# A change to a kernel

A Trainium2 kernel in raw Bass. Each change is traced through the code before it is run; then its result is given, and at the end why.

## The reference

~~~python
import numpy as np
import jax
import jax.numpy as jnp
def _softmax(x, axis=-1):
    return jax.nn.softmax(x, axis=axis)
def _gelu(x):
    return jax.nn.gelu(x, approximate=True)
def _silu(x):
    return jax.nn.silu(x)
def _sigmoid(x):
    return jax.nn.sigmoid(x)
def _layernorm(x, axis=-1, eps=1e-05):
    m = jnp.mean(x, axis=axis, keepdims=True)
    v = jnp.var(x, axis=axis, keepdims=True)
    return (x - m) / jnp.sqrt(v + eps)
def _scatter_add(tgt, idx, src, axis=0):
    return tgt.at[idx].add(src)
def _segment_sum(src, seg, n):
    return jax.ops.segment_sum(src, seg, n)
kernel_name = 'mk_rec_standalone_d1_rec_r8_d40e78'
def setup_inputs(seed: int=0):
    np.random.seed(seed)
    _w = jnp.asarray
    def _rec_inputs():
        import jax
        import jax.numpy as jnp
        _rk = jax.random.key(seed)
        r_inputs = -0.000612844 + 1.00049 * jax.random.normal(jax.random.fold_in(_rk, 1), (512, 50, 32), jnp.float32)
        return r_inputs
    r_inputs = _rec_inputs()
    def _L0_rec_setup():
        import jax, jax.numpy as jnp
        import numpy as np
        key = jax.random.key(seed)
        k1, k2 = jax.random.split(key)
        B, F, E = (256, 50, 32)
        inputs = jax.random.normal(k1, (B, F, E), dtype=jnp.float32)
        limit = np.sqrt(6.0 / (E + E)).astype(np.float32)
        bilinear_kernel = jax.random.uniform(k2, (F, E, E), dtype=jnp.float32, minval=-limit, maxval=limit)
        return {'inputs': inputs, 'bilinear_kernel': bilinear_kernel, 'field_size': F, 'embedding_size': E}
    _L0_rec_all = _L0_rec_setup()
    _L0_rec_in = {k: v for k, v in _L0_rec_all.items() if k in ('bilinear_kernel',)}
    del _L0_rec_all
    return {'r_inputs': r_inputs, 'L0_rec_bilinear_kernel': _L0_rec_in['bilinear_kernel']}
def reference(r_inputs, L0_rec_bilinear_kernel):
    import jax
    import jax.numpy as jnp
    def _L0_rec_ref(inputs, bilinear_kernel, field_size, embedding_size):
        import jax, jax.numpy as jnp
        import numpy as np
        x = jnp.reshape(inputs, (-1, field_size, embedding_size))
        proj = jnp.einsum('bfe,feg->bfg', x, bilinear_kernel)
        out = proj[:, :, None, :] * x[:, None, :, :]
        B = x.shape[0]
        return out.reshape(B, field_size * field_size, embedding_size)
    y = _L0_rec_ref(r_inputs, L0_rec_bilinear_kernel, 50, 32)
    return y
_drawn_inputs = setup_inputs
def setup_inputs(seed=0):
    import zlib
    import numpy as np
    out = dict(_drawn_inputs(seed))
    spreads = {}
    factors = {}
    for name, (base, spread) in spreads.items():
        noise = np.random.default_rng([zlib.crc32(name.encode()), seed]).standard_normal(out[name].shape)
        drawn = base * np.exp(spread * noise) if base else spread * noise
        out[name] = jnp.asarray(drawn.astype(out[name].dtype))
    for name, factor in factors.items():
        out[name] = (out[name] * factor).astype(out[name].dtype)
    return out
~~~

## The kernel

This version passes the check below.

~~~python
import concourse.bass as bass
from concourse import mybir
from contextlib import ExitStack
P = 128
RING = 27
LOTS = [1, 3] + [4] * 49
BANKS = 6
IN_FLIGHT = 8
CHUNKS = [1, 1, 1, 1, 2, 2, 2, 2, 2, 3, 3, 3, 4,
          4, 5, 5, 6, 7] + [9] * 16 + [2]
def spans(counts):
    at = 0
    for n in counts:
        yield at, at + n
        at += n
def field_products_kernel(nc: bass.Bass, x: bass.AP, w: bass.AP, out: bass.AP):
    fp32 = mybir.dt.float32
    ALU = mybir.AluOpType
    B, F, E = x.shape
    TILES = B // P
    ROW = F * E
    FIELDS = TILES * F
    HEAD = ROW // 2
    lots = list(spans(LOTS))
    chunks = list(spans(CHUNKS))
    assert TILES * P == B and lots[-1][1] == FIELDS and chunks[-1][1] == FIELDS
    assert all(a // RING == (b - 1) // RING for a, b in chunks)
    cuts = sorted({a for a, _ in lots} | {a for a, _ in chunks} | set(range(0, FIELDS, F)) | {FIELDS})
    pieces = list(zip(cuts, cuts[1:]))
    pieces_until = {b: k + 1 for k, (_, b) in enumerate(pieces)}
    lot_of = [n for n, (a, b) in enumerate(lots) for _ in range(a, b)]
    chunk_of = [c for c, (a, b) in enumerate(chunks) for _ in range(a, b)]
    def times_stored(c):
        return 16 * (c // IN_FLIGHT + 1)
    x_rows = x.rearrange("(p t) f e -> p (t f e)", p=P)
    w_rows = w.rearrange("f e g -> e f g")
    out_rows = out.rearrange("(p t) q e -> p (t q e)", p=P)
    with ExitStack() as ctx:
        def sb(name, shape):
            return ctx.enter_context(nc.sbuf_tensor(name, shape, fp32, align_bytes=256))
        def ps(name, shape):
            return ctx.enter_context(nc.psum_tensor(name, shape, fp32))
        def sem(name):
            return ctx.enter_context(nc.semaphore(name))
        ring = sb("ring", [P, RING * ROW])
        x_sb = sb("x_sb", [P, TILES * ROW])
        w_sb = sb("w_sb", [E, ROW])
        ident = sb("ident", [P, P])
        xT = sb("xT", [E, 2 * 4 * P])
        xT_ps = ps("xT_ps", [E, 2 * 512])
        proj_ps = ps("proj_ps", [P, BANKS * 512])
        x_head_loaded = sem("x_head_loaded")
        x_tile_loaded = sem("x_tile_loaded")
        x_loaded = sem("x_loaded")
        w_head_loaded = sem("w_head_loaded")
        w_loaded = sem("w_loaded")
        ident_zero = sem("ident_zero")
        ident_ready = sem("ident_ready")
        transposed = sem("transposed")
        xT_ready = sem("xT_ready")
        projected = sem("projected")
        filled = sem("filled")
        stored = [sem(f"stored{s}") for s in range(IN_FLIGHT)]
        w_fields = w_sb[:, :].rearrange("e (f g) -> e f g", g=E)
        with nc.Block() as block:
            @block.sync
            def _(sp):
                sp.dma_start(x_sb[:, 0:HEAD], x_rows[:, 0:HEAD]).then_inc(x_head_loaded, 16)
                sp.dma_start(x_sb[:, HEAD:ROW], x_rows[:, HEAD:ROW]).then_inc(x_tile_loaded, 16)
                sp.dma_start(w_fields[:, 4:F, :], w_rows[:, 4:F, :]).then_inc(w_loaded, 16)
                sp.dma_start(x_sb[:, ROW:TILES * ROW], x_rows[:, ROW:TILES * ROW]).then_inc(x_loaded, 16)
                for c, (a, b) in enumerate(chunks):
                    if c >= IN_FLIGHT:
                        sp.wait_ge(stored[c % IN_FLIGHT], times_stored(c - IN_FLIGHT))
                    sp.wait_ge(filled, pieces_until[b])
                    slot = a % RING
                    sp.dma_start(out_rows[:, a * ROW:b * ROW],
                                 ring[:, slot * ROW:(slot + b - a) * ROW]).then_inc(stored[c % IN_FLIGHT], 16)
                for c in range(len(chunks) - IN_FLIGHT, len(chunks)):
                    sp.wait_ge(stored[c % IN_FLIGHT], times_stored(c))
            @block.gpsimd
            def _(pool):
                nc.gpsimd.memset(ident[:, :], 0.0).then_inc(ident_zero, 1)
                pool.wait_ge(ident_zero, 1)
                nc.gpsimd.affine_select(out=ident[:, :], in_=ident[:, :], compare_op=ALU.not_equal, fill=1.0,
                                        base=0, pattern=[[-1, P]], channel_multiplier=1).then_inc(ident_ready, 1)
            @block.vector
            def _(dve):
                dve.wait_ge(x_head_loaded, 16)
                dve.wait_ge(x_tile_loaded, 16)
                freed = 0
                for a, b in pieces:
                    if a == F:
                        dve.wait_ge(x_loaded, 16)
                    while b > RING and freed <= chunk_of[b - 1 - RING]:
                        dve.wait_ge(stored[freed % IN_FLIGHT], times_stored(freed))
                        freed += 1
                    n = lot_of[a]
                    dve.wait_ge(projected, n + 1)
                    fields = b - a
                    slot = a % RING
                    x_col = (a // F) * ROW
                    proj_col = (n % BANKS) * 512 + (a - lots[n][0]) * E
                    nc.vector.tensor_tensor(
                        out=ring[:, slot * ROW:(slot + fields) * ROW].rearrange("p (i j e) -> p i j e", i=fields, e=E),
                        in0=x_sb[:, x_col:x_col + ROW].rearrange("p (a j e) -> p a j e", a=1, e=E)
                        .to_broadcast([P, fields, F, E]),
                        in1=proj_ps[:, proj_col:proj_col + fields * E].rearrange("p (i a g) -> p i a g", a=1, g=E)
                        .to_broadcast([P, fields, F, E]),
                        op=ALU.mult).then_inc(filled, 1)
            @block.scalar
            def _(act):
                act.dma_start(w_fields[:, 0:4, :], w_rows[:, 0:4, :]).then_inc(w_head_loaded, 16)
                for n, (a, b) in enumerate(lots):
                    half = (n % 2) * 512
                    width = (b - a) * P
                    act.wait_ge(transposed, n + 1)
                    if n >= 2:
                        act.wait_ge(projected, n - 1)
                    nc.scalar.copy(xT[:, half:half + width], xT_ps[:, half:half + width]).then_inc(xT_ready, 1)
            @block.tensor
            def _(pe):
                def transpose(n):
                    a, b = lots[n]
                    half = (n % 2) * 512
                    if n >= 2:
                        pe.wait_ge(xT_ready, n - 1)
                    if a <= F // 2 < b:
                        pe.wait_ge(x_tile_loaded, 16)
                    if a < F < b:
                        pe.wait_ge(x_loaded, 16)
                    for i in range(b - a):
                        last = nc.tensor.transpose(xT_ps[:, half + i * P:half + (i + 1) * P],
                                                   x_sb[:, (a + i) * E:(a + i + 1) * E], ident[:, :])
                    last.then_inc(transposed, 1)
                def project(n):
                    a, b = lots[n]
                    half = (n % 2) * 512
                    bank = (n % BANKS) * 512
                    pe.wait_ge(xT_ready, n + 1)
                    if n >= BANKS:
                        pe.wait_ge(filled, pieces_until[lots[n - BANKS][1]])
                    for i in range(b - a):
                        f = (a + i) % F
                        last = nc.tensor.matmul(proj_ps[:, bank + i * E:bank + (i + 1) * E],
                                                xT[:, half + i * P:half + (i + 1) * P],
                                                w_sb[:, f * E:(f + 1) * E], start=True, stop=True)
                    last.then_inc(projected, 1)
                pe.wait_ge(ident_ready, 1)
                pe.wait_ge(x_head_loaded, 16)
                transpose(0)
                pe.wait_ge(w_head_loaded, 16)
                for n in range(len(lots)):
                    if n + 1 < len(lots):
                        transpose(n + 1)
                    if n == 2:
                        pe.wait_ge(w_loaded, 16)
                    project(n)
_INS = ['r_inputs', 'L0_rec_bilinear_kernel']
def kernel(**inputs):
    import numpy as _np
    import concourse.bacc as _bacc
    from concourse import mybir as _mybir
    from concourse.bass_utils import run_bass_kernel_spmd as _run
    nc = _bacc.Bacc("TRN2", target_bir_lowering=False, num_devices=1)
    arrays, args = {}, []
    for name in _INS:
        a = _np.ascontiguousarray(inputs[name])
        arrays[f"in_{name}_dram"] = a
        args.append(nc.dram_tensor(f"in_{name}_dram", a.shape, _mybir.dt.from_np(a.dtype), kind="ExternalInput").ap())
    b, f, e = inputs['r_inputs'].shape
    out = nc.dram_tensor("out_0_dram", (b, f * f, e), _mybir.dt.float32, kind="ExternalOutput").ap()
    field_products_kernel(nc, *args, out)
    r = _run(nc, [arrays], core_ids=[0])
    return r.results[0]["out_0_dram"]
~~~

## The check

Each version is built for the chip and then run in the instruction-level simulator with its race detector on. The run must end, and the outputs must be finite and agree with the reference within bounds. A version can fail by a data race, a semaphore race, a deadlock, NaN or inf, wrong values, a read of memory that it has not written, or a refusal by the build. The simulator fills memory that was never written with NaN and refuses most reads of bytes that still belong to an earlier tile.

## Change 1, to the kernel above

~~~diff
--- before.py
+++ after.py
@@ -3,11 +3,11 @@
 from contextlib import ExitStack
 P = 128
 RING = 27
-LOTS = [1, 3] + [4] * 49
+LOTS = [1, 2] + [3] * 8 + [1] + [4] * 43
+POOL = list(range(2, 27, 3))
 BANKS = 6
 IN_FLIGHT = 8
-CHUNKS = [1, 1, 1, 1, 2, 2, 2, 2, 2, 3, 3, 3, 4,
-          4, 5, 5, 6, 7] + [9] * 16 + [2]
+CHUNKS = [3, 4, 6, 7, 7] + [9] * 19 + [2]
 def spans(counts):
     at = 0
     for n in counts:
@@ -25,9 +25,11 @@
     chunks = list(spans(CHUNKS))
     assert TILES * P == B and lots[-1][1] == FIELDS and chunks[-1][1] == FIELDS
     assert all(a // RING == (b - 1) // RING for a, b in chunks)
-    cuts = sorted({a for a, _ in lots} | {a for a, _ in chunks} | set(range(0, FIELDS, F)) | {FIELDS})
-    pieces = list(zip(cuts, cuts[1:]))
-    pieces_until = {b: k + 1 for k, (_, b) in enumerate(pieces)}
+    cuts = sorted({a for a, _ in lots} | {a for a, _ in chunks} | set(range(0, FIELDS, F)) | set(range(RING))
+                  | {FIELDS})
+    pieces = [(a, b) for a, b in zip(cuts, cuts[1:]) if a not in POOL]
+    pieces_until = [sum(e <= b for _, e in pieces) for b in range(FIELDS + 1)]
+    pool_until = [sum(f < b for f in POOL) for b in range(FIELDS + 1)]
     lot_of = [n for n, (a, b) in enumerate(lots) for _ in range(a, b)]
     chunk_of = [c for c, (a, b) in enumerate(chunks) for _ in range(a, b)]
     def times_stored(c):
@@ -47,6 +49,7 @@
         w_sb = sb("w_sb", [E, ROW])
         ident = sb("ident", [P, P])
         xT = sb("xT", [E, 2 * 4 * P])
+        proj_sb = sb("proj_sb", [P, len(POOL) * E])
         xT_ps = ps("xT_ps", [E, 2 * 512])
         proj_ps = ps("proj_ps", [P, BANKS * 512])
         x_head_loaded = sem("x_head_loaded")
@@ -60,6 +63,8 @@
         xT_ready = sem("xT_ready")
         projected = sem("projected")
         filled = sem("filled")
+        proj_copied = sem("proj_copied")
+        pool_filled = sem("pool_filled")
         stored = [sem(f"stored{s}") for s in range(IN_FLIGHT)]
         w_fields = w_sb[:, :].rearrange("e (f g) -> e f g", g=E)
         with nc.Block() as block:
@@ -73,6 +78,8 @@
                     if c >= IN_FLIGHT:
                         sp.wait_ge(stored[c % IN_FLIGHT], times_stored(c - IN_FLIGHT))
                     sp.wait_ge(filled, pieces_until[b])
+                    if pool_until[b] > pool_until[a]:
+                        sp.wait_ge(pool_filled, pool_until[b])
                     slot = a % RING
                     sp.dma_start(out_rows[:, a * ROW:b * ROW],
                                  ring[:, slot * ROW:(slot + b - a) * ROW]).then_inc(stored[c % IN_FLIGHT], 16)
@@ -84,6 +91,16 @@
                 pool.wait_ge(ident_zero, 1)
                 nc.gpsimd.affine_select(out=ident[:, :], in_=ident[:, :], compare_op=ALU.not_equal, fill=1.0,
                                         base=0, pattern=[[-1, P]], channel_multiplier=1).then_inc(ident_ready, 1)
+                pool.wait_ge(x_head_loaded, 16)
+                pool.wait_ge(x_tile_loaded, 16)
+                for k, f in enumerate(POOL):
+                    pool.wait_ge(proj_copied, k + 1)
+                    nc.gpsimd.tensor_tensor(
+                        out=ring[:, f * ROW:(f + 1) * ROW].rearrange("p (j e) -> p j e", e=E),
+                        in0=x_sb[:, 0:ROW].rearrange("p (j e) -> p j e", e=E),
+                        in1=proj_sb[:, k * E:(k + 1) * E].rearrange("p (a g) -> p a g", a=1)
+                        .to_broadcast([P, F, E]),
+                        op=ALU.mult).then_inc(pool_filled, 1)
             @block.vector
             def _(dve):
                 dve.wait_ge(x_head_loaded, 16)
@@ -111,6 +128,14 @@
             @block.scalar
             def _(act):
                 act.dma_start(w_fields[:, 0:4, :], w_rows[:, 0:4, :]).then_inc(w_head_loaded, 16)
+                def copy_projection(n):
+                    a, b = lots[n]
+                    if b - 1 in POOL:
+                        k = POOL.index(b - 1)
+                        col = (n % BANKS) * 512 + (b - 1 - a) * E
+                        act.wait_ge(projected, n + 1)
+                        nc.scalar.copy(proj_sb[:, k * E:(k + 1) * E],
+                                       proj_ps[:, col:col + E]).then_inc(proj_copied, 1)
                 for n, (a, b) in enumerate(lots):
                     half = (n % 2) * 512
                     width = (b - a) * P
@@ -118,6 +143,8 @@
                     if n >= 2:
                         act.wait_ge(projected, n - 1)
                     nc.scalar.copy(xT[:, half:half + width], xT_ps[:, half:half + width]).then_inc(xT_ready, 1)
+                    if n >= 1:
+                        copy_projection(n - 1)
             @block.tensor
             def _(pe):
                 def transpose(n):
@@ -140,6 +167,8 @@
                     pe.wait_ge(xT_ready, n + 1)
                     if n >= BANKS:
                         pe.wait_ge(filled, pieces_until[lots[n - BANKS][1]])
+                        if lots[n - BANKS][1] - 1 in POOL:
+                            pe.wait_ge(proj_copied, pool_until[lots[n - BANKS][1]])
                     for i in range(b - a):
                         f = (a + i) % F
                         last = nc.tensor.matmul(proj_ps[:, bank + i * E:bank + (i + 1) * E],
~~~

### Trace

1. The hunks in order.
- `LOTS` becomes [1, 2] + [3]*8 + [1] + [4]*43, `POOL` is new, and `CHUNKS` has 25 entries.
- `cuts` gains every field below 27. `pieces` drops the `POOL` fields. `pieces_until` becomes a list of counts, and `pool_until` is new.
- `proj_sb` [128, 288] fp32 in SBUF is new, as are the semaphores `proj_copied` and `pool_filled`.
- sync: a second wait before some stores.
- gpsimd: nine `tensor_tensor` into `ring`.
- scalar: `copy_projection`, from `proj_ps` to `proj_sb`.
- tensor: an extra wait on `proj_copied` before a bank is reused.

2. Constants. Lots sum to 3 + 24 + 1 + 172 = 200. Chunks sum to 27 + 171 + 2 = 200, with edges 3, 7, 13, 20, 27, 36, 45, 54, ..., 198, 200. Every multiple of 27 up to 189 is an edge, so the ring assert holds; the last chunk (198, 200) gives 7 and 7. `POOL` = 2, 5, ..., 26, nine fields. Lot 1 is (1, 3) and lots 2..9 are (3, 6) .. (24, 27), so each of them ends with a `POOL` field and k = n - 1.

3. Do the input guards still fit the new lots? `HEAD` = 800 columns = 25 fields. The lot (24, 27) satisfies `a <= F // 2 < b`, and earlier lots use fields up to 23. The lot (48, 52) satisfies `a < F < b`. The head weights cover fields 0..3; lots 0 and 1 use 0..2, and lot 2 uses 3..5 after `if n == 2` waits for `w_loaded`. All loads are covered.

4. Fill counts. Below 27 each piece is one field, 18 pieces in all. For chunk 0, `pieces_until[3]` = 2 and `pool_until[3]` = 1. For chunk 1 (3, 7), the counts are 5 (fields 0, 1, 3, 4, 6) and 2. For chunk 4 (20, 27), they are 18 and 9. For chunk 5 `pool_until` is 9 at both ends, so no Pool wait is needed, since Pool wrote nothing there. Each of `filled`, `pool_filled` and `proj_copied` is incremented by one engine only, one per instruction. The counts identify the right instructions.

5. Could Vector overwrite a slot that Pool wrote or the store still reads? Piece (27, 28) has b = 28, `chunk_of[0]` = 0, so it waits `stored[0]` >= 16. That store was issued after `pool_filled` >= 1 and `filled` >= 2. Field 29 reuses slot 2 from chunk 0, behind the same wait. A middle piece such as (45, 48) reaches `chunk_of[20]` = 4, whose store waited `pool_filled` >= 9. The last piece, (198, 200), has b = 200 and reaches `chunk_of[172]` = 21, (171, 180). Lane 21 % 8 = 5 is waited to 16·3 = 48, and sync keeps one store at a time per lane. Pool writes only the first occupancy of its slots, so it needs no free wait.

6. Pool operands. All three are SBUF fp32: `ring`, `x_sb[:, 0:ROW]`, and `proj_sb` broadcast over 50. Shapes are [128, 50, 32] throughout. Pool waits both x loads of tile 0 and `proj_copied` >= k + 1, so columns k·32..k·32+31 are written by Scalar first. Consecutive Pool instructions touch separate outputs and read nothing from each other. The operands are legal and written.

7. Scalar's column: for lot 1, 512 + 1·32 is field 2 in bank 1. For lot 9, bank 3, 1536 + 64 is field 26. `copy_projection(n - 1)` runs for lots 0..9 well before the loop ends, and the last lot, uncopied, holds no Pool field. The wait `projected` >= n + 1 inside covers the matmul.

8. Does the new Scalar wait close a cycle? In iteration n Scalar has finished xT copy n, then waits for project(n - 1), which needs `xT_ready` >= n and transpose(n). Both are already met. Project(7) additionally needs `proj_copied` >= 1, made in Scalar iteration 2. Project(15) needs `proj_copied` >= 9, made in iteration 10. The Vector piece at 27 needs chunk 0's store, which needs Pool's first product and nothing later. Field 47 needs chunk 4, which needs all nine copies, the last after project(9), and that needs `filled` through lot 3 and `proj_copied` >= 3. No cycle forms.

9. Bank reuse. Project(7) into bank 1 waits `filled` >= `pieces_until[3]` = 2 and `proj_copied` >= 1, so both readers of lot 1 are done. Project(15) over lot 9 waits 18 and 9. Project(16) over lot 10 has no Scalar reader. Transposes and xT halves keep their two-deep guards. Tensor writes against the new reads are ordered.

10. Can Scalar and Vector read one bank together? Both wait only `projected` >= n + 1 and nothing orders Scalar's copy of field 5 against Vector's product for field 3, both in bank 2. The Trainium skill's PSUM page says that two engines reading one bank and quadrant in the same cycle raise `PSUM_COLLISION`. Timing: a Vector product covers 1600 elements, over 1.6 µs, while Scalar copies 32 columns as soon as the lot is projected. In steady running Tensor is several lots ahead, so Scalar is in another bank than Vector. The narrow place is lot 2, behind `w_loaded`: Vector has two products to do after `x_tile_loaded`, over 3 µs, while the weights follow on the queue. An overlap needs a late weight load. Neither access is a write, so no data order is missing. This stays a possible, not a certain, fault.

11. Space: `ring` 172800 + `x_sb` 25600 + `w_sb` 6400 + `ident` 512 + `xT` 4096 = 209408; `proj_sb` adds 1152, giving 210560. Usable is about 208 KiB, leaving about 2,200 bytes, and the sizes before `proj_sb` are multiples of 256. PSUM stays at 8 banks. It fits.

12. Weighing. Counts, ring reuse, bank reuse and progress all close. The riskiest new access is Scalar's read of `proj_ps`; against Tensor it is closed by `pe.wait_ge(proj_copied, pool_until[lots[n - BANKS][1]])`. Against Vector it is an unordered pair of reads that the timing should keep apart. The forecast is a pass, with a bank conflict as the main alternative.

Verdict before the run: it passes the check (chance of passing: 71 in 100).

### Result

The version failed with a data race.

~~~text
PsumBankConflict: PSUM bank conflict (core 0): Activation READ(proj_ps) and the earlier DVE READ(proj_ps) both use PSUM bank 3, partitions 0-31, and nothing orders them: the earlier instruction is DVE instruction #2 and engine Activation is only synchronized with DVE instructions through #0.
Prior Instruction I-170 : DVE TensorTensor wait:S[projected]>=2 out=[dt.float32@ring_set+1600:[[43200, 128], [1, 1600]]] in=[dt.float32@x_sb_set:[[6400, 128], [1, 1600]], dt.float32@proj_ps_set+512:[[3072, 128], [32, 1], [0, 50], [1, 32]]] op=AluOpType.mult  update:S[filled]++1
Current Instruction I-357 : ACT TensorCopy wait:S[projected]>=2 out=[dt.float32@proj_sb_set:[[288, 128], [1, 32]]] in=[dt.float32@proj_ps_set+544:[[3072, 128], [1, 32]]]  update:S[proj_copied]++1
~~~

## Trying a fix

Step 10 found this unordered pair. Here it is lot 1: Vector reads `proj_ps` column 512 (field 1), Scalar column 544 (field 2), both after `projected` >= 2. A wait on `proj_copied` in Vector orders lots 1 to 9 without holding Scalar's `xT` copies behind products.

~~~diff
--- before.py
+++ after.py
@@ -115,4 +115,6 @@
                     n = lot_of[a]
                     dve.wait_ge(projected, n + 1)
+                    if lots[n][1] - 1 in POOL:
+                        dve.wait_ge(proj_copied, pool_until[lots[n][1]])
                     fields = b - a
                     slot = a % RING
~~~

Lots 1 to 9 give counts 1 to 9, so each Scalar copy ends before Vector reads that bank. Lot n - 6's Vector reads precede `project(n)` through `filled`, and so Scalar's copy. The new risk is a cycle: copy n needs transpose(n + 1) and project(n), which need only Vector work through lot n - 6. None forms, and space is unchanged. A second fault hidden among Pool's accesses remains possible. Chance of passing: 88 in 100.

The patched version passed the check.

The run confirms that the added Vector wait on `proj_copied` closes the conflict and hides no second fault that the check finds; the patched version was not run on a chip. It cures the fault and keeps all of the change. It gives up one overlap: in lots 1 to 9 Vector's products start only after Scalar's copy. A Scalar wait on `filled` in `copy_projection` could order the pair the other way.

## Why change 1 failed

The deciding rule is on the Trainium skill's PSUM page: accesses by two engines to one bank and quadrant must be ordered, reads against reads included. Before the change Vector alone read `proj_ps`, and `projected` and `filled` ordered it against Tensor's writes. The page reports that overlapping Scalar and Vector reads raised the error on every execute, mostly with wrong data. Whether these two reads overlap on a chip was not run.

The trace in hindsight. Step 10 reached the hazard and cited the right rule, then let it go: "an unordered pair of reads that the timing should keep apart", as step 12 worded it. Estimated durations were taken as a defence, although they order nothing. "Neither access is a write, so no data order is missing" is false against the same page, which gives wrong data for colliding reads.

Step 10 also placed the narrow point at lot 2, while the reported pair is already in lot 1. "Tensor is several lots ahead" was assumed too.

The printed waits showed it: `act.wait_ge(projected, n + 1)` beside `dve.wait_ge(projected, n + 1)`, with no wait of either engine on the other's reads of that lot. The patched version adds one, in Vector. Step 9 orders Tensor's writes against both readers, which leaves the readers themselves unordered.

To carry over. When a change adds a second engine reading a PSUM bank, look for a semaphore that orders it against the other engine's reads of that bank and quadrant as well as against the writes; expected timing does not close the gap.
